# A change to a kernel

A Trainium2 kernel in raw Bass. Each change is traced through the code before it is run; then its result is given, and at the end why.

## The inputs

From the reference program:

~~~python
kernel_name = 'mk_conv_attn_hybrid_d2_conv_nhwc256_r4_748602'
~~~

The reference program's inputs, by name, type and shape:

~~~text
x: float32 [8, 16, 16, 64]
L0_conv_om_kernel: float32 [3, 3, 64, 27]
L0_conv_om_bias: float32 [27]
L0_conv_kernel: float32 [576, 64]
L0_conv_bias: float32 [1, 1, 1, 64]
L1_attn_ln_gamma: float32 [64]
L1_attn_ln_beta: float32 [64]
L1_attn_f_in_proj_w: float32 [256, 64]
L1_attn_f_conv_w: float32 [128, 1, 4]
L1_attn_f_conv_b: float32 [128]
L1_attn_f_x_proj_w: float32 [48, 128]
L1_attn_f_dt_proj_w: float32 [128, 16]
L1_attn_f_dt_proj_b: float32 [128]
L1_attn_f_A_log: float32 [128, 16]
L1_attn_f_D: float32 [128]
L1_attn_f_out_proj_w: float32 [64, 128]
L1_attn_b_in_proj_w: float32 [256, 64]
L1_attn_b_conv_w: float32 [128, 1, 4]
L1_attn_b_conv_b: float32 [128]
L1_attn_b_x_proj_w: float32 [48, 128]
L1_attn_b_dt_proj_w: float32 [128, 16]
L1_attn_b_dt_proj_b: float32 [128]
L1_attn_b_A_log: float32 [128, 16]
L1_attn_b_D: float32 [128]
L1_attn_b_out_proj_w: float32 [64, 128]
L1_ffn_W_gat: float32 [64, 16]
L1_ffn_att_src: float32 [4, 4]
L1_ffn_att_dst: float32 [4, 4]
L1_ffn_b_gat: float32 [16]
L1_ffn_ln_gamma: float32 [16]
L1_ffn_ln_beta: float32 [16]
L1_ffn_W1: float32 [4, 64, 128]
L1_ffn_b1: float32 [4, 128]
L1_ffn_W2: float32 [4, 128, 64]
L1_ffn_b2: float32 [4, 64]
L1_ffn_edge_index: int32 [2, 262144]
~~~

## The kernel

This version passes the check below. Parts that the changes do not touch are left out, as marked.

~~~python
from contextlib import ExitStack
import concourse.bass as bass
from concourse import mybir
P = 128
BATCH, HEIGHT, WIDTH, C = 8, 16, 16, 64
SEQ = HEIGHT * WIDTH
T = BATCH * SEQ
NT = T // P
K2 = 9
OM = 3 * K2
OMW = 32
DI, DS, DTR, TAPS = 128, 16, 16, 4
SEQP = SEQ + 2 * (TAPS - 1)
HALF = T // 2
EDGES = 262144
EPP = EDGES // P
LAST = T - 1
HI, LO = 32, 64
HALVED, QUARTER, TOP = EPP // 2, EPP // 4, 16
LIST = QUARTER + 2 * TOP
LIST_AT = HALVED + QUARTER
KEYS = LIST_AT + LIST
HCH = LIST // 2
CHUNKS = [(e, HCH) for e in range(0, LIST, HCH)]
SRC_BITS = 14
OWNER0 = P // 2
KEY0 = 1 << 24
NO_KEY = -float(1 << 26)
CAP = 56
W = 56
ROUNDS = CAP // 8
OMQ = 4
TPQ = NT // OMQ
DVE_TAPS = [5, 4] + [K2] * (NT - 2)
NPO = T // P
W_AT = (0, 15, 30, 44, W)
HIDDEN_AFTER = ((3, 4), (5, 6), (7,), ())
WCH = len(W_AT) - 1
COUNT_AT, BASE_AT = (4, 7), 9
HATS_AT = (2, 5, 8)
WC_MAX = max(b - a for a, b in zip(W_AT, W_AT[1:]))
POOL_NODES = 5
EARLY, MIDDLE = 2, 3
HEADS, EXP = 4, 4
HE = HEADS * EXP
ROW = HE + HEADS
FOLD = C + ROW
JB = 6
J_BANK = ((0, 6, 2), (6, 12, 3), (12, 16, 0))
TURN_U_AT = (DS // 2, DS + DS // 4 + 2, DS + DS // 2 + 2)
J_GROUP = [0] * 6 + [1] * 6 + [2] * 4
WMAMBA = 13 * 16
HID = 2 * C
LW = 32
BIG = 1.0e30
EXP_LN_TABLE = "natural_log_exp_and_others"
GROUP = 4
STATES = 4 * DS
TURN = STATES
TURNED = TURN // 2 - 1
XK_STREAM, LN_STREAM, COPY_STREAM, Z_STREAM, STATS_STREAM = (24, 20), 6, 10, 12, 14
LEFT_COLUMN = 9 + (P // LW) * 33
LEFT_ROUND = 4 + 8 * LEFT_COLUMN
F32 = mybir.dt.float32
BF16 = mybir.dt.bfloat16
I32 = mybir.dt.int32
ALU = mybir.AluOpType
ACT = mybir.ActivationFunctionType
AX = mybir.AxisListType.X
def turned(n):
    return n // TURN * TURNED + n % TURN // 2 - 1
class Link:
    def __init__(self, eng, sem):
        self.eng, self.sem, self.n = eng, sem, 0
    def __call__(self, ins):
        self.go(ins)
        self.wait()
    def go(self, ins):
        self.n += 1
        ins.then_inc(self.sem, 1)
    def wait(self):
        self.eng.wait_ge(self.sem, self.n)
def program(nc, a, out):
    with ExitStack() as ctx:
        def sb(name, shape, dt=F32):
            return ctx.enter_context(nc.sbuf_tensor(name, shape, dt))
        def sem(name):
            return ctx.enter_context(nc.semaphore(name))
        ps = ctx.enter_context(nc.psum_tensor("ps", [P, 8, 512], F32))
        def banks(lo, n, parts=P):
            return ps[0:parts, lo:lo + n, :].rearrange("p b n -> p (b n)")
        class Arena:
            def __init__(self, name, words):
                self.mem, self.words, self.top = sb(name, [P, words]), words, 0
            def __call__(self, n, dt=F32, parts=P):
                lo, words = self.top, n if dt != BF16 else (n + 1) // 2
                self.top += words
                assert self.top <= self.words, self.top
                v = self.mem[0:parts, lo:lo + words]
                return v if dt == F32 else v.bitcast(dt)
# ... lines 101 to 145 left out
        lns = sb("lns", [P, 6, NT])
        keys = sb("keys", [P, KEYS + CAP])
        listed, comp = keys[:, LIST_AT:KEYS], keys[:, KEYS:KEYS + CAP]
        hi_b = sb("hi_b", [P, LIST], BF16)
        lo_b = sb("lo_b", [P, LIST], BF16)
# ... lines 151 to 211 left out
        edge = ar(EPP)
        first, second = ar(HALVED), ar(HALVED)
        x_dup = ar(NT * 2 * C).rearrange("p (t r c) -> p t r c", t=NT, r=2)
        assert ar.top <= (HI + LO) * HCH // 2
        ar.top = 0
        third, fourth = ar(QUARTER), ar(QUARTER)
        code, code_src, code_lo, code_hi = (ar(LIST, I32) for _ in range(4))
        counted = ar(LIST)
# ... lines 220 to 263 left out
        def chunk_products(wc):
            return prod[:, 0:HE * NPO * wc].rearrange("p (h x j w) -> p h x j w", h=HEADS, x=EXP, j=NPO)
        def chunk_exp(wc):
            return banks(2, 2)[:, 0:HEADS * NPO * wc].rearrange("p (h j w) -> p h j w", h=HEADS, j=NPO)
        def chunk_rows(wc):
            return nb_t[:, 0:ROW * wc].rearrange("p (r w) -> p r w", r=ROW)
        def chunk_weights(wc):
            return e_c[:, 0:HEADS * NPO * wc].rearrange("p (h j w) -> p h j w", h=HEADS, j=NPO)
# ... lines 272 to 314 left out
        res_d = nc.dram_tensor("res_scratch", [T, C], F32).ap()
        tab_d = nc.dram_tensor("node_rows", [T, ROW], F32).ap()
        cnt_d = nc.dram_tensor("hist_scratch", [4, T], F32).ap()
        row_d = nc.dram_tensor("state_rows", [2, 2 * DS, T], F32).ap()
        left_d = nc.dram_tensor("left_scratch", [1, P * (ROW + 1)], F32).ap()
# ... lines 320 to 334 left out
        PRE = ("f_", "b_")
        edge_v = a["edges"].rearrange("r (p e) -> r p e", p=P)
        @block.sync
        def _(sp):
# ... lines 339 to 387 left out
            def row_of(n, i0):
                d, c0 = n // (2 * DS), (n // DS) % 2 * HALF
                return row_d[d, i0:i0 + 1, c0:c0 + HALF].to_broadcast([P, HALF])
            def b_row(grp):
                if grp:
                    sp.wait_ge(s["bx_put"], grp)
                n = TURN * grp + 1
                sp.dma_start(bx, row_of(n, n % DS)).then_inc(s["bx_in"], 16)
            def d_row(m):
                if m >= 2:
                    sp.wait_ge(s["b_put"], m - 1)
                sp.dma_start(bd[m % 2], row_of(2 * m, 2 * m % DS)).then_inc(s[f"bd_in{m % 2}"], 16)
            def c_row(n):
                if n >= GROUP:
                    sp.wait_ge(s["g_ready"], n - GROUP + 3)
                sp.dma_start(cs[n % GROUP], row_of(n, DS + n % DS)).then_inc(s[f"c_in{n % GROUP}"], 16)
# ... lines 404 to 416 left out
            for n in range(GROUP, STATES):
                if n % 2 == 0 and n < STATES - 2:
                    d_row(n // 2 + 1)
                c_row(n)
                if n % TURN == TURN - 2 and n < STATES - 2:
                    b_row(n // TURN + 1)
            sp.wait_ge(s["h_ready"], 3)
# ... lines 424 to 435 left out
        def _(g):
# ... lines 437 to 475 left out
            def tap_weights(d):
                for r in range(2):
                    rr, tap = slice(C * r, C * r + C), (r if d == 0 else 1 - r)
                    g.tensor_tensor(w_tap[d][rr], in_w[d][rr, 0:DI].unsqueeze(1).to_broadcast([C, TAPS // 2, DI]), cw_b[d][rr, tap:TAPS:2, :],
                                    ALU.mult).then_inc(s["taps_ready"], 1)
                    g.wait_ge(s["taps_ready"], 2 * d + r + 1)
# ... lines 482 to 497 left out
            def own_b(grp):
                n = TURN * grp
                d, c0 = n // (2 * DS), n // DS % 2 * HALF
                g.wait_ge(s["bx_in"], 16 * grp + 16)
                g.tensor_tensor(bx, uu[d][:, c0:c0 + HALF], bx, ALU.mult).then_inc(s["bx_ready"], 1)
            def with_c(n):
                g.wait_ge(s["scan_ready"], n + 3)
                g.wait_ge(s[f"c_in{n % GROUP}"], 16 * (n // GROUP) + 16)
                g.wait_ge(s["g_used"], n + 1)
                g.tensor_tensor(gg[n % 2], hh[n % 3], cs[n % GROUP], ALU.mult).then_inc(s["g_ready"], 1)
# ... lines 508 to 525 left out
            for n in range(STATES - 1):
                with_c(n)
                if n % TURN == TURN - 3 and n < STATES - 3:
                    own_b(n // TURN + 1)
            g.sem_inc(s["pause_step"], 1)
# ... lines 531 to 565 left out
        def _(pe):
# ... lines 567 to 590 left out
            def om_turn():
                pe.wait_ge(s["omt_ready"], 1)
                for i in range(TPQ):
                    m = pe.transpose(ps[:, 5, P * i:P * i + P], om_t[:, P * i:P * i + P], ident[:])
                m.then_inc(s["om_ready"], 1)
            def xk_part(n):
                b, tau, hf = n // 4, (n // 2) % 2, n % 2
                if n >= 1:
                    pe.wait_ge(s["xk_ready"], n)
                pe.matmul(ps[:, 7, 0:288], xc[:, b, P * tau:P * tau + P],
                          w_cv[:].rearrange("p k n -> p (k n)")[:, 288 * hf:288 * hf + 288], start=True, stop=True).then_inc(s["xk_psum"], 1)
            def conv_tail(i):
# ... lines 603 to 610 left out
                for t in range(K2):
                    for tau in range(2):
                        m = pe.matmul(o, s_t[i % 2][:, 2 * t + tau, :], xk[b % 2][:, tau, C * t:C * t + C],
                                      start=(t == 0 and tau == 0), stop=(t == K2 - 1 and tau == 1))
                m.then_inc(s["conv_out"], 1)
            def owners_before():
                pe.wait_ge(s["own_ready"], 1)
                pe.wait_ge(s["hist_ready"], 1)
                for c in range(CAP):
                    m = pe.matmul(ps[:, 4, P:2 * P], tri[:], own1[:, c, :], start=(c == 0), stop=(c == CAP - 1))
                m.then_inc(s["base_psum"], 1)
            def slot_table():
                pe.wait_ge(s["pay_ready"], 2)
                for c in range(CAP):
                    m = pe.matmul(ps[:, 4, 2 * P:2 * P + 2 * W], own1[:, c, :], pay[:, c, :, :].rearrange("p h w -> p (h w)"),
                                  start=(c == 0), stop=(c == CAP - 1))
                m.then_inc(s["ell_psum"], 1)
            def hist_chunk(ch):
                pe.wait_ge(s["onehot_ready"], ch + 1)
                for e in range(0, CHUNKS[ch][1], 4):
                    for q in range(4):
                        m = pe.matmul(ps[32 * q:32 * q + 32, 4, 0:LO], one_hi[:, :, e + q], one_lo[:, :, e + q],
                                      start=(ch == 0 and e == 0), stop=(ch == len(CHUNKS) - 1 and e == CHUNKS[ch][1] - 4),
                                      tile_position=(0, 32 * q))
                m.then_inc(s["onehot_used"], 1)
            def stream(n, bank, c0=0):
                for _ in range(n):
                    pe.matmul(ps[:, bank, c0:512], tri[:], iota_n[:, c0 // 4:].unsqueeze(1).to_broadcast([P, 4, P - c0 // 4]), start=True, stop=True)
# ... lines 639 to 641 left out
            for n in range(4):
                xk_part(n)
                if n >= 2:
                    stream(XK_STREAM[n - 2], 4)
            for i in range(NT):
                pe.wait_ge(s["s_ready"], i + 1)
                if i < 2:
                    pe.wait_ge(s["s2_ready"], i + 1)
                for q in range(3):
# ... lines 651 to 657 left out
                    m.then_inc(s["st_psum"], 1)
                    if q == 1 and i < NT - 2:
                        xk_part(4 + 2 * i)
                if i == NT - 2:
# ... lines 662 to 666 left out
                    pe.matmul(ps[:, 7, 192:192 + HE], cent, w_gat[:], start=True, stop=True).then_inc(s["fold_psum"], 1)
                elif i == NT - 1:
                    pe.wait_ge(s["fold_ready"], 5)
                    for d in range(2):
# ... lines 671 to 676 left out
                if i < NT - 2:
                    xk_part(5 + 2 * i)
                if i in COUNT_AT:
                    hist_chunk(COUNT_AT.index(i))
                elif i == BASE_AT:
                    owners_before()
            conv_tail(NT - 1)
# ... lines 684 to 686 left out
            for i in range(NT):
                if i == NT - TPQ:
                    stream(LN_STREAM, 3)
                if i in (0, NT - TPQ):
                    pe.wait_ge(s["xn2_ready"], 1 + (i > 0))
# ... lines 692 to 696 left out
            for d in range(2):
                pe.matmul(ps[:, 7, DI * d:DI * d + DI], xd_w[d][:], dp_w[d][:], start=True, stop=True).then_inc(s["dtw_psum"], 1)
            stream(COPY_STREAM, 5)
            pe.wait_ge(s["xnt_ready"], 4)
            pe.wait_ge(s["taps_ready"], 4)
            def project_x(d):
                for hf in range(2):
# ... lines 704 to 710 left out
                    m.then_inc(s["xs_psum"], 1)
                    if d == 0 and hf == 0:
                        pe.wait_ge(s["res_back"], 16)
                        pe.wait_ge(s["left_known"], 1)
# ... lines 715 to 719 left out
            def project_z(d):
                for hf in range(2):
                    if d == 0:
                        pe.wait_ge(s["rows_kept"], 2 + hf + 1)
                    else:
                        pe.wait_ge(s["sp_abs"], 2 + hf + 1)
                        pe.wait_ge(s["sp_relu"], 2 + hf + 1)
                    for q in (2 * hf, 2 * hf + 1):
                        m = pe.matmul(ps[:, 4 * d + q, :], in_w[d][0:C, DI:2 * DI], xnt[0:C, 2 * q:2 * q + 2, TAPS - 1:TAPS - 1 + SEQ],
                                      start=True, stop=True)
                    m.then_inc(s["z_psum"], 1)
# ... lines 731 to 752 left out
            def b_columns():
                pe.wait_ge(s["rows_kept"], 4)
                for t in range(NT):
                    m = pe.transpose(ps[:, 4 + t // 8, 4 * DS * (t % 8):4 * DS * (t % 8) + 4 * DS], rows[:, P * t:P * t + P], ident[0:4 * DS, 0:4 * DS])
                m.then_inc(s["bt_psum"], 1)
            def turn_u(blk):
                d, c0 = blk // 2, (blk % 2) * HALF
                pe.wait_ge(s["uu_ready"], d + 1)
                for q in range(HALF // P):
                    m = pe.transpose(ps[:, 2 + q // 4, P * (q % 4):P * (q % 4) + P], uu[d][:, c0 + P * q:c0 + P * q + P], ident[:])
                m.then_inc(s["ut_psum"], 1)
            def turn_back(n):
                a = turned(n)
                pe.wait_ge(s["ub_ready"], a + 1)
                pe.wait_ge(s["scan_ready"], n + 1)
                for q in range(HALF // P):
                    m = pe.transpose(ps[:, 6 + q // 4, P * (q % 4):P * (q % 4) + P], ub[a % 2][:, P * q:P * q + P], ident[:])
                m.then_inc(s["ub_put"], 1)
            def add_state(n):
                if n == STATES - 1:
                    pe.wait_ge(s["last_ready"], 1)
                else:
                    pe.wait_ge(s["g_ready"], n + 3)
                for q in range(2):
                    m = pe.matmul(ps[:, 4 + q, :], ident[:], gg[n % 2][:, 512 * q:512 * q + 512], start=False, stop=True, skip_group_check=True)
                m.then_inc(s["g_used"], 1)
            def skip_path(blk):
                d, c0 = blk // 2, (blk % 2) * HALF
                for q in range(2):
                    pe.matmul(ps[:, 4 + q, :], diag_d[d][:], xs[d][:, c0 + 512 * q:c0 + 512 * q + 512], start=True, stop=True)
            def token_out(j, parts=slice(0, P)):
                j0, j1, bank = J_BANK[J_GROUP[j]]
                return ps[parts, bank, FOLD * (j - j0):FOLD * (j - j0) + FOLD]
            def out_rest(j):
                j0, j1, bank = J_BANK[J_GROUP[j]]
                pe.matmul(ps[:, bank, FOLD * (j - j0):FOLD * (j - j0) + 2 * FOLD], res_t[:, j // 2, :], fold, start=(j == j0), stop=True,
                          skip_group_check=True)
            def out_forward(j):
                pe.matmul(token_out(j), zs[0][:, j:T:NPO], o_w[0][:], start=False, stop=True, skip_group_check=True)
            def out_backward(j, half):
                at = slice(C * half, C * half + C)
                return pe.matmul(token_out(j, at), zs[1][:, HALF * half + j:HALF * half + HALF:NPO], o_w[1][:], start=False, stop=True,
                                 tile_position=(0, C * half), skip_group_check=True)
# ... lines 796 to 803 left out
            for n in range(STATES):
                blk, i = n // DS, n % DS
                if n == 2 * DS:
                    pe.wait_ge(s["ut_ready"], 4)
                if n % 2 and n % TURN > 1:
                    turn_back(n)
                if n == 0:
                    pe.wait_ge(s["bt_ready"], 2)
                    skip_path(0)
                elif i == 3 and blk:
                    pe.wait_ge(s["yg_ready"], blk)
                    skip_path(blk)
                if n >= 3:
                    add_state(n - 3)
                if n in TURN_U_AT:
                    b = TURN_U_AT.index(n) + 1
                    pe.wait_ge(s["ut_ready"], b)
                    turn_u(b)
                if blk == 2 and i >= 4:
                    j = i - 4
                    if j % 2 == 0:
                        out_rest(j)
                    out_forward(j)
                elif blk == 3 and i >= 4:
                    out_backward(i - 4, 0)
            add_state(STATES - 3)
# ... lines 830 to 839 left out
            for grp in range(3):
                for j in range(J_BANK[grp][0], J_BANK[grp][1]):
                    m = out_backward(j, 1)
                m.then_inc(s["t2_psum"], 1)
            stream(STATS_STREAM, 6)
            for jp in range(NPO // 2):
                if jp % 4 == 0:
# ... lines 847 to 850 left out
            def expert_bias(h):
                if h:
                    pe.wait_ge(s["eo_read"], 2)
                for bank in (0, 1, 4, 5):
                    pe.matmul(ps[:, bank, :], sel[:, 0:1].to_broadcast([96, P]), b2_part.unsqueeze(1).to_broadcast([96, 2, EXP * C]),
                              start=True, stop=True)
            def expert_out(n):
                h, e = n // EXP, n % EXP
                if e == 0:
                    expert_bias(h)
                pe.wait_ge(s["hid_ready"], n + 1)
                for jl in range(8):
                    o = 256 * (jl % 2) + C * e
                    at = 512 * (jl % 2) + P * (jl // 2)
                    m = pe.matmul(ps[:, 4 * (jl // 4) + (jl % 4) // 2, o:o + C], hid[n % 2][:, at:at + P], w2[:, e, :],
                                  start=False, stop=True, skip_group_check=True)
                m.then_inc(s["eo_psum"], 1)
# ... lines 868 to 882 left out
        def _(act):
# ... lines 884 to 897 left out
            def hats(q):
                ii = slice(TPQ * q, TPQ * q + TPQ)
                act.wait_ge(s["off_ready"], q + 1)
                f(wx[:, ii], wx[:, ii], ACT.Abs, bias=pl[:]).then_inc(s["abs_step"], 1)
                f(wy[:, ii], wy[:, ii], ACT.Abs, bias=ph[:]).then_inc(s["abs_step"], 1)
                act.wait_ge(s["abs_step"], 2 * q + 1)
                f(wx[:, ii], wx[:, ii], ACT.Relu, scale=-1.0, bias=1.0)
                act.wait_ge(s["abs_step"], 2 * q + 2)
                m = f(wy[:, ii], wy[:, ii], ACT.Relu, scale=-1.0, bias=1.0)
                if q == 0:
                    m = f(msk[:], om[:, :, 2 * K2:OM], ACT.Sigmoid)
                m.then_inc(s["hat_ready"], 1)
            def xk_copy(n):
                b, tau, hf = n // 4, (n // 2) % 2, n % 2
                act.wait_ge(s["xk_psum"], n + 1)
                if b >= 2:
                    act.wait_ge(s["conv_out"], 2 * b - 2)
                f(xk[b % 2][:, tau, 288 * hf:288 * hf + 288], ps[:, 7, 0:288], ACT.Copy).then_inc(s["xk_ready"], 1)
            def ln_root(n):
                sl = slice(TPQ * (n // 2), TPQ * (n // 2) + TPQ)
                act.wait_ge(s["ln_var"], n + 1)
                f(lns[:, 4, sl], lns[:, 3, sl], ACT.Sqrt).then_inc(s["ln_std"], 1)
            for n in range(4):
                xk_copy(n)
                if n == 1:
                    hats(0)
            for i in range(NT):
                if i >= 2:
                    act.wait_ge(s["conv_out"], i - 1)
                for q in range(3):
                    n = 3 * i + q
                    act.wait_ge(s["st_psum"], n + 1)
                    f(s_t[i % 2][:, 6 * q:6 * q + 6, :].rearrange("p n q -> p (n q)"), banks(2 * (n % 2), 2)[:, 0:6 * P], ACT.Copy).then_inc(s["st_ready"], 1)
                    if q == 1 and i < NT - 2:
                        xk_copy(4 + 2 * i)
                if i in HATS_AT:
                    xk_copy(5 + 2 * i)
                    hats(HATS_AT.index(i) + 1)
                if i == NT - 2:
                    act.wait_ge(s["fold_psum"], 2)
                    act.wait_ge(s["taps_ready"], 4)
                    f(wg_t, ps[0:HE, 7, 0:2 * C], ACT.Copy).then_inc(s["fold_ready"], 1)
                    for r in range(2):
                        rr, at = slice(C * r, C * r + C), FOLD * r + C
                        f(fold[rr, at:at + HE], ps[rr, 7, 192:192 + HE], ACT.Copy).then_inc(s["fold_ready"], 1)
                if i >= 6 and i % 2 == 0:
                    ln_root(i // 2 - 3)
                if i < NT - 2 and i not in HATS_AT:
                    xk_copy(5 + 2 * i)
                if i == NT - 2:
                    act.wait_ge(s["fold_psum"], 3)
                    for r in range(2):
                        rr, at = slice(C * r, C * r + C), FOLD * r + C + HE
                        f(fold[rr, at:at + HEADS], ps[rr, 7, 192 + HE:192 + ROW], ACT.Copy).then_inc(s["fold_ready"], 1)
                elif i == NT - 1:
                    act.wait_ge(s["fold_psum"], 5)
                    for d in range(2):
                        f(o_w[d][:, C:FOLD], ps[:, 7, 256 + 32 * d:256 + 32 * d + ROW], ACT.Copy).then_inc(s["fold_ready"], 1)
            ln_root(5)
            act.wait_ge(s["s_ready"], NT)
            for part in range(2):
                sl = slice(0, NT - TPQ) if part == 0 else slice(NT - TPQ, NT)
                act.wait_ge(s["xn_ready"], 3 + part)
                f(xn2[:, sl, 0, :], x_tok[:, sl], ACT.Copy)
                f(xn2[:, sl, 1, :], x_tok[:, sl], ACT.Copy).then_inc(s["xn2_ready"], 1)
                if part == 0:
                    ln_root(6)
                    ln_root(7)
            act.wait_ge(s["gb_in"], 32)
            act.wait_ge(s["xnt_zero"], 1)
            for part in range(2):
                act.wait_ge(s["xnt_psum"], part + 1)
                bb = slice(0, 6) if part == 0 else slice(6, 8)
                for r in range(2):
                    rr = slice(C * r, C * r + C)
                    f(xnt[rr, bb, TAPS - 1 - r:TAPS - 1 - r + SEQ], ps[rr, 3 * part:3 + part, :].rearrange("p b n -> p (b n)").rearrange("p (b s) -> p b s", s=SEQ),
                      ACT.Identity, scale=gb[rr, 0:1], bias=gb[rr, 1:2]).then_inc(s["xnt_ready"], 1)
            act.wait_ge(s["wmamba_in"], WMAMBA)
            for d in range(2):
                act.wait_ge(s["dtw_psum"], 2)
                f(dt_w[d][:], ps[:, 7, DI * d:DI * d + DI], ACT.Copy).then_inc(s["dtw_ready"], 1)
            cols = [slice(HALF * hf, HALF * hf + HALF) for hf in range(2)]
            def silu_z(d):
                for hf in range(2):
                    act.wait_ge(s["z_psum"], 2 * d + hf + 1)
                    f(zs[d][:, cols[hf]], banks(4 * d + 2 * hf, 2), ACT.Silu).then_inc(s["z_ready"], 1)
            for d in range(2):
                for hf in range(2):
                    act.wait_ge(s["xs_psum"], 2 * d + hf + 1)
                    f(xs[d][:, cols[hf]], banks(4 * d + 2 * hf, 2), ACT.Silu, bias=vec[d][:, 0:1]).then_inc(s["xs_ready"], 1)
                    if d == 0 and hf == 0:
                        act.wait_ge(s["look_read"], 1)
                        act.wait_ge(s["rest_t_psum"], 1)
# ... lines 991 to 1005 left out
            def decay(n):
                d, c0, lo = n // (2 * DS), n // DS % 2 * HALF, 1 - n // (2 * DS)
                if n >= 3:
                    act.wait_ge(s["scan_ready"], n)
                if 2 * DS <= n < 2 * DS + 3:
                    act.wait_ge(s["da_zero"], n - 2 * DS + 4)
                f(da[n % 3].rearrange("p (b s) -> p b s", s=SEQ)[:, :, lo:lo + SEQ - 1],
                  dtv[d][:, c0:c0 + HALF].rearrange("p (b s) -> p b s", s=SEQ)[:, :, lo:lo + SEQ - 1], ACT.Exp,
                  scale=neg_a[d][:, n % DS:n % DS + 1]).then_inc(s["da_ready"], 1)
            def put_b(n):
                m = n // 2
                act.wait_ge(s[f"bd_in{m % 2}"], 16 * (m // 2) + 16)
                act.wait_ge(s["scan_ready"], n + 1)
                f(banks(0, 2), bd[m % 2], ACT.Copy).then_inc(s["b_put"], 1)
# ... lines 1020 to 1028 left out
            def u_copy(blk):
                act.wait_ge(s["ut_psum"], blk + 1)
                if blk < 2:
                    act.wait_ge(s["z_psum"], 4)
                f(u_tok[blk], banks(2, 2), ACT.Copy).then_inc(s["ut_ready"], 1)
            def with_b(n):
                blk, a = n // DS, turned(n)
                if a >= 2:
                    act.wait_ge(s["ub_put"], a - 1)
                else:
                    act.wait_ge(s["dt_ready"], 2)
                act.wait_ge(s["ut_ready"], blk + 1)
                act.wait_ge(s["bt_ready"], 2)
                for q in range(HALF // P):
                    m = f(ub[a % 2][:, P * q:P * q + P], u_tok[blk][:, P * q:P * q + P], ACT.Copy,
                          scale=b_col[blk // 2][:, (blk % 2) * (HALF // P) + q, n % DS:n % DS + 1])
                m.then_inc(s["ub_ready"], 1)
            for n in range(STATES):
                if n == 2 * DS:
                    act.wait_ge(s["dt_ready"], 2)
                if n and n % 2 == 0:
                    put_b(n)
                if n >= 2:
# ... lines 1052 to 1057 left out
                if n == 0:
                    u_copy(0)
                    act.wait_ge(s["bt_psum"], 1)
                    for d in range(2):
                        f(b_col[d][:], banks(4, 2).rearrange("p (t n) -> p t n", t=NT)[:, :, 2 * DS * d:2 * DS * d + DS], ACT.Copy).then_inc(s["bt_ready"], 1)
                elif n in TURN_U_AT:
                    u_copy(TURN_U_AT.index(n) + 1)
                if n % 2 and (n + 2) % TURN > 1 and n + 2 < STATES:
                    with_b(n + 2)
            f(pause[:, 3:4], ident[:, 0:1], ACT.Sqrt)
# ... lines 1068 to 1072 left out
            def hidden(n):
                h, e = n // EXP, n % EXP
                act.wait_ge(s["hid_psum"], n + 1)
                if n >= 2:
                    act.wait_ge(s["eo_psum"], n - 1)
                f(hid[n % 2], banks(6, 2), ACT.Gelu, bias=b1[:, e:e + 1]).then_inc(s["hid_ready"], 1)
                if e == 0 and h:
                    experts_read()
            def experts_read():
                act.wait_ge(s["eo_psum"], EXP)
                for hf in range(2):
                    j0 = 4 * hf
                    f(eo[:, j0:j0 + 4].rearrange("p j e c -> p (j e c)"), banks(4 * hf, 2), ACT.Copy).then_inc(s["eo_read"], 1)
# ... lines 1086 to 1112 left out
        def _(v):
            k = Link(v, s["dve_step"])
            def bc(ap, axis, n):
                shape = list(ap.unsqueeze(axis).shape)
                shape[axis] = n
                return ap.unsqueeze(axis).to_broadcast(shape)
# ... lines 1119 to 1137 left out
            k(tt(gnv[:, 0, :], gnm[:, :, 1], gnv[:, 0, :], ALU.subtract))
            ts(gnv[:, 0, :], gnv[:, 0, :], 1e-5, None, ALU.add).then_inc(s["var_ready"], 1)
            v.wait_ge(s["std_ready"], 1)
            k(v.reciprocal(gnv[:, 1, :], gnv[:, 1, :]))
            stt(out=gnv[:, 2, :], in0=gnm[:, :, 0], scalar=-1.0, in1=gnv[:, 1, :], op0=ALU.mult, op1=ALU.mult).then_inc(s["gn_ready"], 1)
            v.wait_ge(s["const_ready"], 1)
            for b in range(BATCH):
                ts(xpad[0:C, b, 1:1 + HEIGHT, 1:1 + WIDTH], ps[0:C, b // 2, (b % 2) * SEQ:(b % 2) * SEQ + SEQ].rearrange("p (y x) -> p y x", x=WIDTH),
                   gnm[0:C, b, 0:1], gnv[0:C, 1, b:b + 1], ALU.subtract, ALU.mult).then_inc(s["xhat_ready"], 1)
            k(ts(pi_tmp[:, 0:1], iota_pi[:], 4, None, ALU.arith_shift_right))
            k(ts(pi_tmp[:, 1:2], iota_pi[:], 15, None, ALU.bitwise_and))
            k(v.tensor_copy(ph[:], pi_tmp[:, 0:1]))
            k(v.tensor_copy(pl[:], pi_tmp[:, 1:2]))
            k(v.tensor_copy(pf[:], iota_pi[:]))
            v.wait_ge(s["edge_in"], 32)
            k(ts(e_off, src_i, -float(KEY0), None, ALU.add))
            k(stt(out=edge, in0=dst_i, scalar=-float(1 << SRC_BITS), in1=e_off, op0=ALU.mult, op1=ALU.subtract))
            def fold_keys(upper, lower, src, n):
                k.go(tt(upper, src[:, 0:n], src[:, n:2 * n], ALU.max))
                k(tt(lower, src[:, 0:n], src[:, n:2 * n], ALU.min))
            def sift(upper, lower, to, step):
                def pairs(x):
                    return x.rearrange("p (a two b) -> p a two b", two=2, b=step)
                k(tt(pairs(to), pairs(upper), pairs(lower)[:, :, ::-1, :], ALU.min))
                k(tt(pairs(upper), pairs(upper), pairs(lower)[:, :, ::-1, :], ALU.max))
            def take_top(src, at):
                for r in range(TOP // 8):
                    o = listed[:, at + 8 * r:at + 8 * r + 8]
                    k(v.max(out=o, in_=src))
                    k(v.match_replace(out=src, in_to_replace=o, in_values=src, imm_value=NO_KEY))
            fold_keys(first, second, edge, HALVED)
            sift(first, second, keys[:, 0:HALVED], HALVED // 2)
            def read_om():
                v.wait_ge(s["om_ready"], 1)
                tt(om[:].rearrange("p (q i) n -> p i q n", q=OMQ), ps[:, 5, :].rearrange("p (i q n) -> p i q n", i=TPQ, q=OMQ)[:, :, :, 0:OM],
                   b_om[:].unsqueeze(1).unsqueeze(1).to_broadcast([P, TPQ, OMQ, OM]), ALU.add).then_inc(s["om_read"], 1)
            def offsets(q):
                ii = slice(TPQ * q, TPQ * q + TPQ)
                for i2 in range(2):
                    jj = slice(TPQ * q + i2, TPQ * q + TPQ, 2)
                    k.go(tt(wy[:, jj], bc(om[:, jj, 0:2 * K2:2], 3, HEIGHT),
                            bc(iota_y[:, i2, :].rearrange("p (k y) -> p k y", k=K2), 1, TPQ // 2), ALU.add))
                tt(wx[:, ii], bc(om[:, ii, 1:2 * K2:2], 3, WIDTH), bc(iota_x[:], 1, TPQ), ALU.add).then_inc(s["off_ready"], 1)
            def masks(q):
                ii = slice(TPQ * q, TPQ * q + TPQ)
                v.wait_ge(s["hat_ready"], q + 1)
                k(ts(msk[:, ii], msk[:, ii], 2.0, None, ALU.mult))
                tt(wx[:, ii], wx[:, ii], bc(msk[:, ii], 3, WIDTH), ALU.mult).then_inc(s["wx_ready"], 1)
            read_om()
            v.wait_ge(s["om_read"], 1)
            offsets(0)
            take_top(keys[:, 0:HALVED], QUARTER)
            def second_fold():
                upper = listed[:, 0:QUARTER]
                fold_keys(upper, third, first, QUARTER)
                sift(upper, third, fourth, QUARTER // 2)
                sift(upper, fourth, third, QUARTER // 4)
                sift(upper, third, keys[:, HALVED:LIST_AT], QUARTER // 8)
                take_top(keys[:, HALVED:LIST_AT], QUARTER + TOP)
            def digits():
                k(ts(code, listed, -1.0, None, ALU.mult))
                k.go(ts(code_src, code, (1 << SRC_BITS) - 1, None, ALU.bitwise_and))
                k.go(ts(code_lo, code, SRC_BITS - 1, 2 * (LO - 1), ALU.arith_shift_right, ALU.bitwise_and))
                k(ts(code_hi, code, SRC_BITS + 6, None, ALU.arith_shift_right))
                k.go(stt(out=lo_b[:], in0=code_src, scalar=float(LAST), in1=code_lo, op0=ALU.is_lt, op1=ALU.add))
                k.go(v.tensor_copy(hi_b[:], code_hi))
                k(ts(counted, code_src, LAST - 0.5, NO_KEY, ALU.is_gt, ALU.mult))
                k(tt(listed, listed, counted, ALU.add))
            def conv_sum(i):
                v.wait_ge(s["conv_out"], i + 1)
                tt(x_tok[:, i, :], x_tok[:, i, :], ps[:, 5 + i % 2, 0:C], ALU.add).then_inc(s["t1_ready"], 1)
            def norm(dst, src, diff, sq, st, n, width, out_sem):
                k(v.tensor_reduce(out=st[:, 0, :], in_=src, axis=AX, op=ALU.add))
                k(ts(st[:, 1, :], st[:, 0, :], 1.0 / width, None, ALU.mult))
                k(tt(diff, src, bc(st[:, 1, :], 2, width), ALU.subtract))
                k(tt(sq, diff, diff, ALU.mult))
                k(v.tensor_reduce(out=st[:, 2, :], in_=sq, axis=AX, op=ALU.add))
                ts(st[:, 3, :], st[:, 2, :], 1.0 / width, 1e-5, ALU.mult, ALU.add).then_inc(s["ln_var"], 1)
                v.wait_ge(s["ln_std"], n)
                k(v.reciprocal(st[:, 5, :], st[:, 4, :]))
                m = tt(dst, diff, bc(st[:, 5, :], 2, width), ALU.mult)
                if out_sem is None:
                    k(m)
                else:
                    m.then_inc(out_sem, 1)
            def spread(g, src):
                half = slice(TPQ * (g % 2), TPQ * (g % 2) + TPQ)
                for j in range(TPQ):
                    k.go(v.bn_stats(out=st6[:, half, :][:, j, :], in_=src[:, j, :]))
                k.wait()
                for j in range(TPQ):
                    k.go(v.bn_aggr(out=mv[:, half, :][:, j, :], in_=st6[:, half, :][:, j, :]))
                k.wait()
                sl = slice(TPQ * g, TPQ * g + TPQ)
                ts(lns[:, 3, sl], mv[:, half, 1], 1e-5, None, ALU.add).then_inc(s["ln_var"], 1)
            def scaled(g, n, dst, src, done):
                sl = slice(TPQ * g, TPQ * g + TPQ)
                v.wait_ge(s["ln_std"], n)
                k(v.reciprocal(lns[:, 5, sl], lns[:, 4, sl]))
                for j in range(TPQ):
                    m = ts(dst[:, j, :], src[:, j, :], mv[:, TPQ * (g % 2) + j, 0:1], lns[:, 5, TPQ * g + j:TPQ * g + j + 1], ALU.subtract, ALU.mult)
                    if done is not None and j == TPQ - 1:
                        m.then_inc(done, 1)
                    else:
                        k.go(m)
                k.wait()
            def ln_first(g):
                v.wait_ge(s["t1_ready"], TPQ * g + TPQ)
                spread(g, x_tok[:, TPQ * g:TPQ * g + TPQ])
            def ln_second(g):
                sl = slice(TPQ * g, TPQ * g + TPQ)
                scaled(g, 2 * g + 1, un, x_tok[:, sl], None)
                tt(x_tok[:, sl], x_tok[:, sl], un, ALU.add).then_inc(s["res_ready"], 1)
                spread(g, un)
            def ln_end(g):
                v.wait_ge(s["res_out"], 16 * g + 16)
                scaled(g, 2 * g + 2, x_tok[:, TPQ * g:TPQ * g + TPQ], un, s["xn_ready"])
            def onehots(ch, part):
                e0, en = CHUNKS[ch]
                if part == 0 and ch:
                    v.wait_ge(s["onehot_used"], ch)
                for x in range(part * (HI + LO) // 4, (part + 1) * (HI + LO) // 4):
                    if x < HI:
                        m = ts(one_hi[:, x, 0:en], hi_b[:, e0:e0 + en], float(x - HI // 2), None, ALU.is_equal)
                    else:
                        m = ts(one_lo[:, x - HI, 0:en], lo_b[:, e0:e0 + en], float(2 * (x - HI)), None, ALU.is_equal)
                    if x < HI + LO - 1:
                        k.go(m)
                    else:
                        m.then_inc(s["onehot_ready"], 1)
            def extract(r):
                k(v.max(out=comp[:, 8 * r:8 * r + 8], in_=listed))
                k(v.match_replace(out=listed, in_to_replace=comp[:, 8 * r:8 * r + 8], in_values=listed, imm_value=NO_KEY))
            def taps(i):
                if i >= 2:
                    v.wait_ge(s["st_psum"], 3 * i - 3)
                kk = slice(0, DVE_TAPS[i])
                tt(s_buf[i % 2][:, kk], bc(wy[:, i, kk], 3, WIDTH), bc(wx[:, i, kk], 2, HEIGHT), ALU.mult).then_inc(s["s_ready"], 1)
            def edge_digits():
                k(ts(key_i[:], comp, -1.0, None, ALU.mult))
                k(ts(int_a[:, 0, :], key_i[:], SRC_BITS + 4, None, ALU.arith_shift_right))
                k(ts(owner[:], int_a[:, 0, :], float(OWNER0), None, ALU.add))
                k(v.tensor_copy(owner_b[:], owner[:]))
                k(ts(int_a[:, 0, :], key_i[:], 4, 127, ALU.arith_shift_right, ALU.bitwise_and))
                k(ts(dig[:, 0, :], int_a[:, 0, :], 1.0, None, ALU.add))
                k(ts(int_a[:, 1, :], key_i[:], SRC_BITS, 15, ALU.arith_shift_right, ALU.bitwise_and))
                k(ts(int_a[:, 2, :], key_i[:], 15, None, ALU.bitwise_and))
                k(stt(out=dig[:, 1, :], in0=int_a[:, 2, :], scalar=16.0, in1=int_a[:, 1, :], op0=ALU.mult, op1=ALU.add))
                k(v.memset(same[:, 0:1], 0.0))
                k(tt(same[:, 1:CAP], owner[:, 1:CAP], owner[:, 0:CAP - 1], ALU.is_equal))
                k(v.tensor_tensor_scan(run[:], same[:], same[:], 0.0, ALU.mult, ALU.add))
            def owner_rows():
                v.wait_ge(s["onehot_used"], len(CHUNKS))
                v.tensor_copy(hist_s[:], ps[:, 4, 0:LO]).then_inc(s["hist_ready"], 1)
                tt(own1, bc(iota_n[:], 1, CAP), bc(owner_b[:], 2, P), ALU.is_equal).then_inc(s["own_ready"], 1)
            def ranks():
                v.wait_ge(s["own_ready"], 1)
                v.wait_ge(s["base_psum"], 1)
                k(ts(base_b[:], ps[:, 4, P:2 * P], float(P), None, ALU.min))
                k(tt(look, own1, bc(base_b[:], 1, CAP), ALU.mult))
            def slots():
                for half in (P // 2, P // 4, P // 8):
                    k(tt(look[:, :, 0:half], look[:, :, 0:half], look[:, :, half:2 * half], ALU.add))
                k(v.tensor_reduce(out=slot[:], in_=look[:, :, 0:P // 8], axis=AX, op=ALU.add))
                v.sem_inc(s["look_read"], 1)
                k(tt(slot[:], slot[:], run[:], ALU.add))
            def payload(half):
                if half == 0:
                    k(tt(slot1, bc(iota_n[:, 0:W], 1, CAP), bc(slot[:], 2, W), ALU.is_equal))
                tt(pay[:, :, half, :], slot1, bc(dig[:, half, :], 2, W), ALU.mult).then_inc(s["pay_ready"], 1)
            def left_over():
                k(ts(same[:], slot[:], W - 0.5, -2.0 * NO_KEY, ALU.subtract, ALU.mult))
                k(tt(comp, same[:], comp, ALU.min))
                ts(key_tmp, keys[:], 0.5 - KEY0, 0.0, ALU.is_gt, ALU.add, accum_out=nleft[:, 0:1]).then_inc(s["left_count"], 1)
            def slot_list():
                v.wait_ge(s["ell_psum"], 1)
                v.tensor_copy(ell[:].rearrange("p h w -> p (h w)"), ps[:, 4, 2 * P:2 * P + 2 * W]).then_inc(s["ell_read"], 1)
                v.wait_ge(s["ell_read"], 1)
                k(v.tensor_copy(ell_i[:, 0, :], ell[:, 1, :]))
                k(ts(ell_i[:, 1, :], ell_i[:, 0, :], 4, None, ALU.arith_shift_right))
                k(ts(ell_i[:, 2, :], ell_i[:, 0, :], 15, None, ALU.bitwise_and))
                k(ts(jslot[:, 1, :], ell[:, 0, :], 1.0, 0.0, ALU.subtract, ALU.max))
                k(ts(jslot[:, 0, :], ell[:, 0, :], 0.5, -100.0, ALU.is_lt, ALU.mult))
                k(tt(jslot[:, 0, :], jslot[:, 0, :], ell_i[:, 2, :], ALU.add))
                stt(out=src_idx[:], in0=jslot[:, 1, :], scalar=16.0, in1=ell_i[:, 1, :], op0=ALU.mult, op1=ALU.add).then_inc(s["idx_ready"], 1)
                k(tt(pen[:], bc(jslot[:, 0, :], 1, NPO), bc(iota_j[:], 2, W), ALU.is_equal))
                k(ts(pen[:], pen[:], 1.0, BIG, ALU.subtract, ALU.mult))
            def left_rounds():
                v.wait_ge(s["left_psum"], 1)
                k(v.reduce_max(nleft[0:1, 1:2], ps[0:1, 4, 3 * P:4 * P], AX))
                k(ts(nleft_i[0:1, 1:2], nleft[0:1, 1:2], 7.0, None, ALU.add))
                ts(nleft_i[0:1, 0:1], nleft_i[0:1, 1:2], 3, None, ALU.arith_shift_right).then_inc(s["left_known"], 1)
            def ahead(i):
                if i == 7:
                    edge_digits()
                elif i == 10:
                    owner_rows()
                elif i == 12:
                    ranks()
                if i % TPQ == 0:
                    masks(i // TPQ)
                    v.wait_ge(s["wx_ready"], i // TPQ + 1)
            def behind(i):
                if i == 2:
                    digits()
                    onehots(0, 0)
                elif i == 3:
                    offsets(1)
                    onehots(0, 1)
                    onehots(0, 2)
                elif i == 4:
                    onehots(0, 3)
                elif i == 5:
                    for r in range(4):
                        extract(r)
                elif i == 6:
                    for r in range(4, ROUNDS):
                        extract(r)
                    offsets(2)
                elif i == 7:
                    ln_first(0)
                    onehots(1, 0)
                elif i == 8:
                    for part in range(1, 4):
                        onehots(1, part)
                elif i == 9:
                    ln_second(0)
                    offsets(3)
                elif i == 10:
                    ln_end(0)
                elif i == 11:
                    ln_first(1)
                elif i == 12:
                    slots()
                elif i == 13:
                    payload(0)
                    ln_second(1)
                elif i == 14:
                    payload(1)
                    left_over()
                elif i == 15:
                    ln_end(1)
                    ln_first(2)
            masks(0)
            v.wait_ge(s["wx_ready"], 1)
            taps(0)
            taps(1)
            second_fold()
            v.wait_ge(s["xb_ready"], 1)
            for i in range(2, NT):
                ahead(i)
                if i >= 3:
                    conv_sum(i - 3)
                taps(i)
                behind(i)
            ln_second(2)
            conv_sum(NT - 3)
            conv_sum(NT - 2)
            ln_end(2)
            conv_sum(NT - 1)
            ln_first(3)
            ln_second(3)
            ln_end(3)
            left_rounds()
            slot_list()
            def softplus_low(d):
                v.wait_ge(s["sp_exp"], d + 1)
                k(ts(sp_c[d], uu[d], 1.0, 1.0, ALU.add, ALU.subtract))
                k(tt(sp_c[d], uu[d], sp_c[d], ALU.subtract))
            def softplus_sum(d):
                v.wait_ge(s["sp_ln"], d + 1)
                k(tt(sp_c[d], sp_c[d], sp_ln[d], ALU.add))
                v.wait_ge(s["sp_relu"], 2 * d + 2)
                tt(dtv[d], dtv[d], sp_c[d], ALU.add).then_inc(s["dt_ready"], 1)
            def no_decay(d, at):
                first = 0 if d == 0 else SEQ - 1
                v.memset(da[at].rearrange("p (b s) -> p b s", s=SEQ)[:, :, first:first + 1], 0.0).then_inc(s["da_zero"], 1)
            for d in range(2):
                for hf in range(2):
# ... lines 1417 to 1424 left out
            def scan_state(n):
# ... lines 1426 to 1433 left out
                if e == 0:
                    v.wait_ge(s["b_made"], n // 2 + 1)
                elif n % TURN > 1:
                    v.wait_ge(s["ub_put"], turned(n) + 1)
                else:
# ... lines 1439 to 1443 left out
            def gated(blk):
                d, c0 = blk // 2, (blk % 2) * HALF
                v.wait_ge(s["g_used"], 16 * blk + 18)
                tt(zs[d][:, c0:c0 + HALF], zs[d][:, c0:c0 + HALF], banks(4, 2), ALU.mult).then_inc(s["yg_ready"], 1)
            v.wait_ge(s["dt_ready"], 2)
            v.wait_ge(s["uu_ready"], 1)
            for n in range(STATES):
# ... lines 1451 to 1455 left out
                scan_state(n)
                if n % DS == 1 and n > DS:
                    gated(n // DS - 1)
            v.wait_ge(s["scan_ready"], STATES + 2)
# ... lines 1460 to 1468 left out
            def tokens(grp):
                j0, j1, bank = J_BANK[grp]
                return ps[:, bank, 0:FOLD * (j1 - j0)].rearrange("p (j n) -> p j n", n=FOLD)
# ... lines 1472 to 1498 left out
            def lrelu(dst, src):
                return stt(out=dst, in0=src, scalar=0.2, in1=src, op0=ALU.mult, op1=ALU.max)
# ... lines 1501 to 1524 left out
            def flat(x):
                return x.rearrange("p h j w -> p (h j) w")
# ... lines 1527 to 1529 left out
                def step(ins):
                    done[0] += 1
                    ins.then_inc(s["left_step"], 1)
                    v.wait_ge(s["left_step"], at + done[0])
# ... lines 1534 to 1571 left out
            with v.If(rounds > 0):
                with v.Fori(0, rounds) as r:
                    ls = s["left_step"]
                    v.max(out=m8[:], in_=keys[:]).then_inc(ls, 1)
                    v.wait_ge(ls, r * LEFT_ROUND + 1)
                    v.memset(pause[:, 1:2], 0.0).then_inc(ls, 1)
                    v.match_replace(out=keys[:], in_to_replace=m8[:], in_values=keys[:], imm_value=NO_KEY).then_inc(ls, 1)
                    v.wait_ge(ls, r * LEFT_ROUND + 3)
                    v.memset(pause[:, 1:2], 0.0).then_inc(ls, 1)
# ... lines 1581 to 1651 left out
INS = ["x", "att_blk", "om_kernel", "om_bias", "kernel", "bias", "edges", "ln_gb", "w_gat", "att", "rows16", "w1", "b1", "w2", "b2"] + [
# ... lines 1653 to 1655 left out
    def c(v):
        return np.ascontiguousarray(v)
# ... lines 1658 to 1672 left out
        def m(n):
            return np.asarray(w["L1_attn_" + p + n])
# ... lines 1675 to 1684 left out
def kernel(**inputs):
    import numpy as np
    import concourse.bacc as bacc
    from concourse.bass_utils import run_bass_kernel_spmd
    nc = bacc.Bacc("TRN2", target_bir_lowering=False, num_devices=1)
    arrays = laid_out(**{n: np.asarray(v) for n, v in inputs.items()})
    a = {n: nc.dram_tensor("dram_" + n, arrays[n].shape, mybir.dt.from_np(arrays[n].dtype), kind="ExternalInput").ap() for n in INS}
    out = nc.dram_tensor("out", [T, C], F32, kind="ExternalOutput").ap()
    program(nc, a, out)
    r = run_bass_kernel_spmd(nc, [{"dram_" + n: arrays[n] for n in INS}], core_ids=[0])
    return r.results[0]["out"].reshape(BATCH, HEIGHT, WIDTH, C)
~~~

## The check

Each version is built for the chip and then run in the instruction-level simulator with its race detector on. The run must end, and the outputs must be finite and agree with the reference within bounds. A version can fail by a data race, a semaphore race, a deadlock, NaN or inf, wrong values, a read of memory that it has not written, or a refusal by the build. The simulator fills memory that was never written with NaN and refuses most reads of bytes that still belong to an earlier tile. The race detector takes semaphore waits and drains, with what follows from them, as order. Queue order serves between TensorE's matmuls and transposes, except in the row-tile case below; on another engine it does not order a compute instruction's write after an earlier compute instruction's read, whatever the distance. It also counts as data races, when nothing orders them, two engines on one PSUM bank and 32-partition quadrant, reads included; two matmuls from different row tiles of one tiling mode into one bank and quadrant; and two Pool instructions in which different Q7 cores both read or both write the same 16 partitions, the cores being counted from each operand's start partition. A wait on an engine's compute instruction covers its earlier compute instructions. Most reads of SBUF or PSUM bytes last written under another tensor's name are refused, padding included.

## Change 1, to the kernel above

~~~diff
--- before.py
+++ after.py
@@ -36,7 +36,7 @@
 W_AT = (0, 15, 30, 44, W)
 HIDDEN_AFTER = ((3, 4), (5, 6), (7,), ())
 WCH = len(W_AT) - 1
-COUNT_AT, BASE_AT = (4, 7), 9
+COUNT_AT, BASE_AT = (6, 8), 9
 HATS_AT = (2, 5, 8)
 WC_MAX = max(b - a for a, b in zip(W_AT, W_AT[1:]))
 POOL_NODES = 5
@@ -58,7 +58,7 @@
 STATES = 4 * DS
 TURN = STATES
 TURNED = TURN // 2 - 1
-XK_STREAM, LN_STREAM, COPY_STREAM, Z_STREAM, STATS_STREAM = (24, 20), 6, 10, 12, 14
+XK_STREAM, LN_STREAM, COPY_STREAM, Z_STREAM, STATS_STREAM = (10, 8), 6, 10, 12, 14
 LEFT_COLUMN = 9 + (P // LW) * 33
 LEFT_ROUND = 4 + 8 * LEFT_COLUMN
 F32 = mybir.dt.float32
@@ -930,8 +930,9 @@
                     f(s_t[i % 2][:, 6 * q:6 * q + 6, :].rearrange("p n q -> p (n q)"), banks(2 * (n % 2), 2)[:, 0:6 * P], ACT.Copy).then_inc(s["st_ready"], 1)
                     if q == 1 and i < NT - 2:
                         xk_copy(4 + 2 * i)
+                if i < NT - 2:
+                    xk_copy(5 + 2 * i)
                 if i in HATS_AT:
-                    xk_copy(5 + 2 * i)
                     hats(HATS_AT.index(i) + 1)
                 if i == NT - 2:
                     act.wait_ge(s["fold_psum"], 2)
@@ -942,8 +943,6 @@
                         f(fold[rr, at:at + HE], ps[rr, 7, 192:192 + HE], ACT.Copy).then_inc(s["fold_ready"], 1)
                 if i >= 6 and i % 2 == 0:
                     ln_root(i // 2 - 3)
-                if i < NT - 2 and i not in HATS_AT:
-                    xk_copy(5 + 2 * i)
                 if i == NT - 2:
                     act.wait_ge(s["fold_psum"], 3)
                     for r in range(2):
@@ -1166,7 +1165,6 @@
                     k(v.max(out=o, in_=src))
                     k(v.match_replace(out=src, in_to_replace=o, in_values=src, imm_value=NO_KEY))
             fold_keys(first, second, edge, HALVED)
-            sift(first, second, keys[:, 0:HALVED], HALVED // 2)
             def read_om():
                 v.wait_ge(s["om_ready"], 1)
                 tt(om[:].rearrange("p (q i) n -> p i q n", q=OMQ), ps[:, 5, :].rearrange("p (i q n) -> p i q n", i=TPQ, q=OMQ)[:, :, :, 0:OM],
@@ -1186,14 +1184,8 @@
             read_om()
             v.wait_ge(s["om_read"], 1)
             offsets(0)
-            take_top(keys[:, 0:HALVED], QUARTER)
-            def second_fold():
-                upper = listed[:, 0:QUARTER]
-                fold_keys(upper, third, first, QUARTER)
-                sift(upper, third, fourth, QUARTER // 2)
-                sift(upper, fourth, third, QUARTER // 4)
-                sift(upper, third, keys[:, HALVED:LIST_AT], QUARTER // 8)
-                take_top(keys[:, HALVED:LIST_AT], QUARTER + TOP)
+            sift(first, second, keys[:, 0:HALVED], HALVED // 2)
+            upper = listed[:, 0:QUARTER]
             def digits():
                 k(ts(code, listed, -1.0, None, ALU.mult))
                 k.go(ts(code_src, code, (1 << SRC_BITS) - 1, None, ALU.bitwise_and))
@@ -1339,22 +1331,26 @@
                     v.wait_ge(s["wx_ready"], i // TPQ + 1)
             def behind(i):
                 if i == 2:
+                    offsets(1)
+                    sift(upper, third, fourth, QUARTER // 2)
+                    sift(upper, fourth, third, QUARTER // 4)
+                elif i == 3:
+                    sift(upper, third, keys[:, HALVED:LIST_AT], QUARTER // 8)
+                    take_top(keys[:, HALVED:LIST_AT], QUARTER + TOP)
+                elif i == 4:
                     digits()
                     onehots(0, 0)
-                elif i == 3:
-                    offsets(1)
+                elif i == 5:
+                    offsets(2)
                     onehots(0, 1)
                     onehots(0, 2)
-                elif i == 4:
+                elif i == 6:
                     onehots(0, 3)
-                elif i == 5:
-                    for r in range(4):
+                    for r in range(3):
                         extract(r)
-                elif i == 6:
-                    for r in range(4, ROUNDS):
+                elif i == 7:
+                    for r in range(3, ROUNDS):
                         extract(r)
-                    offsets(2)
-                elif i == 7:
                     ln_first(0)
                     onehots(1, 0)
                 elif i == 8:
@@ -1382,7 +1378,8 @@
             v.wait_ge(s["wx_ready"], 1)
             taps(0)
             taps(1)
-            second_fold()
+            take_top(keys[:, 0:HALVED], QUARTER)
+            fold_keys(upper, third, first, QUARTER)
             v.wait_ge(s["xb_ready"], 1)
             for i in range(2, NT):
                 ahead(i)
~~~

### Trace

**Step 1. The hunks in order.**
- `COUNT_AT` goes from (4, 7) to (6, 8). It moves the two `hist_chunk` calls on TensorE (bank 4, `onehot_ready`, `onehot_used`).
- `XK_STREAM` goes from (24, 20) to (10, 8). Fewer filler matmuls write bank 4.
- On ScalarE, `xk_copy(5 + 2 * i)` now always comes directly after the three `s_t` copies, before `hats` and `ln_root` (bank 7, `xk_psum`, `xk_ready`).
- The first `sift` moves from before `read_om()` to after `offsets(0)`.
- `second_fold` is dissolved and `upper = listed[:, 0:QUARTER]` becomes a plain name. `take_top(keys[:, 0:HALVED], QUARTER)` moves to after `taps(1)`, and `fold_keys(upper, third, first, QUARTER)` follows it.
- `behind` is rescheduled: sifts at 2 and 3, second `take_top` at 3, `digits` at 4, one-hots of chunk 0 at 4, 5, 6, extracts 0..2 at 6 and 3..6 at 7. `offsets(1)` moves to 2, `offsets(2)` to 5.

**Step 2. TensorE waits of chunk 0.** Does `hist_chunk(0)` at i = 6 close a cycle? It needs `onehot_ready` >= 1, given by the last instruction of `onehots(0, 3)` in `behind(6)`. VectorE reaches that after `conv_sum(3)` (`conv_out` >= 4) and `taps(6)` (`st_psum` >= 3*6-3 = 15, that is, TensorE's i = 0..4). ScalarE's `act.wait_ge(s["conv_out"], i - 1)` at i = 5 asks for 4 as well. The body of `conv_tail` and its call in the loop are left out, so its place is known only from these waits. Nothing printed asks TensorE's i = 6 tail from VectorE before `behind(6)`.

**Step 3. Chunk 1 and the owners.** `onehots(1, 0)` in `behind(7)` waits `onehot_used` >= 1, given by TensorE at i = 6 after `behind(6)`. `hist_chunk(1)` at i = 8 waits `onehot_ready` >= 2, given in `behind(8)`; VectorE gets there with `taps(8)` needing `st_psum` >= 21, TensorE's i = 6. `owner_rows` at `ahead(10)` waits `onehot_used` >= 2, from i = 8, and `owners_before` at i = 9 waits on `own_ready` from `ahead(10)`. For `taps(9)`, `st_psum` >= 24 is i = 7. These levels increase without a loop.

**Step 4. ScalarE reorder.** Can `xk_copy` in front of `ln_root` block? `xk_copy(17)` at i = 6 waits `xk_psum` >= 18, from TensorE's `xk_part(5 + 2 * i)`, issued before `hist_chunk` of that trip. `xk_part(17)` waits `xk_ready` >= 17, the copies 0..16, and `xk_copy(16)` came at q = 1. So the copy depends only on earlier work. `ln_root(0)` at i = 6 waits `ln_var` >= 1 from `ln_first(0)` in `behind(7)`; there `t1_ready` >= 4 is satisfied by `conv_sum(0..3)`, finished by i = 6, and `taps(7)` needs `st_psum` 18, i = 5. At i = 8, `hats(3)` waits `off_ready` >= 4 from `behind(9)`, whose `ln_second(0)` needs `ln_std` 1, already given at i = 6. No cycle.

**Step 5. Offsets.** `offsets(1)` in `behind(2)` gives `off_ready` 2 for `hats(1)` at ScalarE's i = 2; `masks(1)` at `ahead(4)` waits `hat_ready` >= 2. `offsets(2)` in `behind(5)` gives 3 for `hats(2)` at i = 5, and `masks(2)` runs at `ahead(8)`. Group g writes tokens 4g..4g+3 of `wx` and `wy`, while `taps` reads token i only after its mask. The order is kept.

**Step 6. The folds over the arena.** With EPP = 2048, HALVED = 1024 and QUARTER = 512: `edge` lies at words 6144..8191, `first` at 8192..9215, `second` at 9216..10239. After `ar.top = 0`, `third` is 0..511, `fourth` 512..1023, and `code` onward starts at 1024. Is anything overwritten before use? `fold_keys(upper, third, first, QUARTER)` reads `first` after the sift changed it, and writes `third` over dead `src_i`. `digits` does not reach `first`, and it runs only in `behind(4)`, after the fold. The Link waits after each of these. Every sift operand is written: `third`, then `fourth` in `behind(2)`, then `keys[:, HALVED:LIST_AT]` in `behind(3)`. Columns 512..543 of `listed` come from the two `take_top` calls, both before `digits`. So `listed` is whole by then.

**Step 7. Extracts against their reader.** `comp` is `keys[:, KEYS:KEYS + CAP]`, with LIST = 544, LIST_AT = 1536, KEYS = 2080, so columns 2080..2135, 56 keys. `extract(r)` writes `comp[:, 8 * r:8 * r + 8]`, for r = 0..6 (ROUNDS = 7). The reader is `edge_digits`: `k(ts(key_i[:], comp, -1.0, None, ALU.mult))`, all 56 columns. Its place is `ahead`: `if i == 7: edge_digits()`. No hunk reaches those lines; the hunk at 1339 begins at the end of `ahead`, with a context line.

The loop runs `ahead(i)`, `conv_sum(i - 3)`, `taps(i)`, `behind(i)`. Previously `behind(5)` and `behind(6)` ran r = 0..6, before `ahead(7)`. Now `behind(6)` runs `range(3)`, columns 0..23 of `comp`, then `ahead(7)` runs `edge_digits`, and only `behind(7)` runs `range(3, ROUNDS)`, columns 24..55.

Can something else have written columns 24..55? The printed writers of `keys` are the sift into 0:HALVED, the sift into HALVED:LIST_AT, `listed` in 1536..2079, and `extract`. `left_over` writes `comp` much later, at `behind(14)`. So 32 of 56 columns per partition are read before any printed write.

**Step 8. What the read gives.** All is on one engine in program order with Link waits, so no schedule changes the order. The unwritten bytes hold the simulator's NaN, and the first instruction of `edge_digits` takes them in. If some omitted line initialised them, `key_i`, `owner` and `dig` would miss the keys of rounds 3..6 and the values would be wrong.

**Step 9. Forecast.** The waits of steps 2 to 5 and the overlays of step 6 hold. The fault of step 7 is certain and comes at trip 7: `edge_digits` reads `comp[:, 24:56]` before `extract(3..6)` writes it. The forecast is a read of never-written memory; NaN is its close neighbour under another name, and wrong values stand behind it.

Verdict before the run: it reads memory that it has not written, or goes out of bounds (chance of passing: 3 in 100).

### Result

The version read memory that it had not written, or went out of bounds.

~~~text
RuntimeError: Attempt to read data for sbuf tensor keys (id: 62) accessed memory that's partially uninitialized
~~~

## Trying a fix

Step 7 found this fault. The message's `keys` holds `comp` in columns 2080 to 2135; at trip 7 `edge_digits` reads all 56, while `extract` has written only 24. That gap fits "partially uninitialized". The id 62 is only the tensor's number. The reader has to follow the last extract.

~~~diff
--- before.py
+++ after.py
@@ -1321,5 +1321,5 @@
                 ts(nleft_i[0:1, 0:1], nleft_i[0:1, 1:2], 3, None, ALU.arith_shift_right).then_inc(s["left_known"], 1)
             def ahead(i):
-                if i == 7:
+                if i == 8:
                     edge_digits()
                 elif i == 10:
~~~

`behind(7)` ends all seven extract rounds before `ahead(8)`, so `edge_digits` finds 56 written columns. Its printed consumers start with `owner_rows` at trip 10, and it adds no wait on another engine. The new risk is scratch shared with `ln_first(0)` or `onehots(1, 0)`, which now run first, through lines left out. A second fault hidden by the first is possible, but the wait levels of the moved calls recount without a cycle. Chance of passing: 88 in 100.

The patched version passed the check.

The run confirms that all 56 columns of `comp` are written before `edge_digits` reads them and that neither later trips nor scratch sharing hides a second fault in the simulator; the patched version was not run on a chip. The patch cures the fault and keeps the whole change. It gives up only the earlier place of `edge_digits`, by one trip. Running all of the extracts in `behind(6)` would be another place to mend, untested.

## Why change 1 failed

The rule comes from the check: a version can fail by a read of memory that it has not written. Before change 1, the extracts in `behind(5)` and `behind(6)` protected the read in `ahead(7)`.

A chip would be harmed too: by the code's order, any keys that rounds 3 to 6 extract would be missing from `key_i`, `owner` and `dig`, and stale bytes would be decoded in their place (not run).

The trace in hindsight. The forecast was right. Step 7 decided it, by laying `range(3)` and `range(3, ROUNDS)` against the untouched `if i == 7:` and the order of `ahead` and `behind`. Its list of the printed writers of `keys` is incomplete. It leaves out `v.match_replace(out=keys[:], ...)` in the left-over rounds, which runs long after trip 7, and the `match_replace` of `take_top`, which writes only columns 0 to 1535 outside `listed`. Neither changes anything here. Step 2 placed `conv_tail` through waits alone, since its call and part of its body are left out. Step 7's "before any printed write" left room for an omitted initialisation, and step 8 kept wrong values open; the message settles both, since the bytes were uninitialised. The patched version's pass supports steps 2 to 6 for the simulator, as it keeps the rest of the schedule.

To carry over. When a change moves part of a series of producer calls to a later trip of a hand-made schedule, find the trip and the half of the trip (`ahead` or `behind`) in which the unmoved consumer reads their output, and check that every producer call whose bytes it reads still comes before it.
